# Transformer block with multi-head attention and capacity-limited expert feed-forward

A Trainium2 kernel in raw Bass, and a series of changes to it. Each change is traced through the code, then its result is given.

Each engine runs its own instruction stream, and counting semaphores order them. The PE loops over the experts through `ps` banks 0 and 1 (hidden products) and 2 and 3 (output products), while the scalar engine, the DVE and the pool engine split operands into high and low parts and the sync engine moves weights and rows. Between expert steps, `first_max` sends scores of head groups 0 and 1 through banks 4 and 5, and the DVE reduces them into `negm`; two passes per expert give 16, which is 8 per group. Attention then runs group by group: `max_scores` prepares the maxima of the next pair in banks 0 to 3, `turn_max` transposes maxima in bank 7, the scalar engine copies them to `mrow`, and `load_max` places them in `stack`. The pool engine adds the bias and the gathered expert rows to `acc`, and the DVE adds the projected attention.

## The inputs

The reference program's inputs, by name, type and shape:

~~~text
L0_attn_hidden_states: float32 [4, 512, 256]
L0_attn_Wqkv_w: float32 [768, 256]
L0_attn_Wqkv_b: float32 [768]
L0_attn_out_w: float32 [256, 256]
L0_attn_out_b: float32 [256]
L0_ffn_gate_weight: float32 [8, 256]
L0_ffn_wi: float32 [8, 256, 1024]
L0_ffn_wo: float32 [8, 1024, 256]
~~~

## The kernel

This version passes the check below. Parts that the changes do not touch are left out, as marked.

~~~python
from contextlib import ExitStack
import concourse.bass as bass
from concourse import mybir
F32 = mybir.dt.float32
F32R = mybir.dt.float32r
BF16 = mybir.dt.bfloat16
I32 = mybir.dt.int32
ALU = mybir.AluOpType
ACT = mybir.ActivationFunctionType
AX_X = mybir.AxisListType.X
P = 128
Q_TERMS = (0, 0, 1, 1, 0, 2)
K_TERMS = (0, 1, 0, 1, 2, 0)
def before(index, limit):
    return index < limit if isinstance(index, int) else True
def after(index, limit):
    return index > limit if isinstance(index, int) else True
def transformer_block(nc, x_in, wqkv_in, bqkv_in, wo_in, bo_in, gate_in, wi_in, wout_in, out):
    B, S, D = x_in.shape
    T = B * S
    NT = T // P
    TB = S // P
    KT = D // P
    H = 16
    HD = D // H
    E, _, FF = wi_in.shape
    CAP = int(1.25 * T / E)
    CAP += CAP % 2
    FT = FF // P
    HALF = FT // 2
    SLOTS = E * CAP
    EPS = 1e-5
    SCALE = float(HD) ** -0.5
    NTERM = len(Q_TERMS)
    MAX_ROW = NTERM * HD
    ROWS = MAX_ROW + 2
    HG = 4
    GROUPS = B * H // HG
    PAIRS = GROUPS // 2
    GPB = H // HG
    ROW_TILES = [(r, min(P, CAP - r)) for r in range(0, CAP, P)]
    VG = D + E
    QK_TILES = 2 * KT
    RING = 3
    XT_BANKS = (0, 4)
    STACK = H * S
    assert S == 4 * P and D == 2 * P and FT == 8 and len(ROW_TILES) == 3 and GPB == 4 and HG * HD * 2 == P
    ctx = ExitStack()
    with ctx:
        def sem(name):
            return ctx.enter_context(nc.semaphore(name))
        base = (nc.sbuf_base + 31) // 32 * 32
        ARENA = 206 * 1024
        ctx.enter_context(nc.sbuf_tensor("arena", [P, ARENA // 4], F32))
# ... lines 55 to 66 left out
        def new(name, shape, dtype):
            return place(name, shape, dtype)[0]
# ... lines 69 to 158 left out
        ps = ctx.enter_context(nc.psum_tensor("ps", [P, 8, 512], F32))
        parts_d = nc.dram_tensor("parts_scratch", [B, 2, 3, D, S], BF16).ap()
        xd_d = nc.dram_tensor("slots_scratch", [SLOTS + T, D], F32).ap()
        yd_d = nc.dram_tensor("expert_rows_scratch", [SLOTS, D], F32).ap()
# ... lines 163 to 179 left out
        w_lo = [sem(f"w_lo{k}") for k in range(4)]
        s_yhalf = sem("s_yhalf")
        d_xd0 = sem("d_xd0")
        d_xd, s_xdT, s_xdh, s_xdl = sem("d_xd"), sem("s_xdT"), sem("s_xdh"), sem("s_xdl")
        s_h, s_gelu, s_gh, s_gl = sem("s_h"), sem("s_gelu"), sem("s_gh"), sem("s_gl")
        s_y, s_yT, s_yb, s_yr, d_y = sem("s_y"), sem("s_yT"), sem("s_yb"), sem("s_yr"), sem("d_y")
        d_gather = [sem(f"d_gather{b}") for b in range(B)]
        s_wy, s_comb = sem("s_wy"), sem("s_comb")
        d_stack = sem("d_stack")
        s_vz, s_vslot = sem("s_vz"), sem("s_vslot")
        s_smax, s_red, s_mhi, s_msplit = sem("s_smax"), sem("s_red"), sem("s_mhi"), sem("s_msplit")
        s_mT, s_mev = sem("s_mT"), sem("s_mev")
        d_mrow = [sem("d_mrow0"), sem("d_mrow1")]
        s_st, s_exp, s_pv, s_po = sem("s_st"), sem("s_exp"), sem("s_pv"), sem("s_po")
# ... lines 194 to 196 left out
        def piece(k, wi_t, wo_t):
            half = k % 2
            if k < 2:
                return wi_t[:, :, half * HALF * P:(half + 1) * HALF * P]
            return wo_t[:, half * HALF:(half + 1) * HALF, :]
# ... lines 202 to 205 left out
        N_QK = B * QK_TILES
        def stack_at(pair, is_k):
            p4 = pair % 4
            return p4 * 2 * HG * S + (p4 // 2) * STACK + (STACK if is_k else 0)
        def wait_used(eng, k, e):
            if k < 2:
                eng.wait_ge(s_h, FT * e + HALF * (k + 1))
            else:
                eng.wait_ge(s_yhalf if k == 2 else s_y, e + 1)
        LOADS_W, LOADS_SMALL = 4, 1
        STACK_LOADS = 2 * NTERM + 1
        block = ctx.enter_context(nc.Block())
        @block.sync
        def _(sp):
            for b in range(B):
                sp.dma_start(acc[:, b * TB:(b + 1) * TB, :], x_tiles[b]).then_inc(d_x[b], 16)
            def load_piece(k, e):
                if after(e, 0):
                    sp.wait_ge(w_lo[k], e)
                if k < 2:
                    src = wi_flat[:, bass.ds(e * KT, KT), (k % 2) * HALF * P:(k % 2 + 1) * HALF * P]
                else:
                    src = wout_flat[:, bass.ds(e * FT + (k % 2) * HALF, HALF), :]
                sp.dma_start(piece(k, raw_wi, raw_wo), src).then_inc(d_raw[k], 16)
            def load_rows(e):
                sp.wait_ge(s_xdT, e)
                sp.dma_start(xd[:, 0:2, :], xd_d[bass.ds(e * CAP, 2 * P), :].rearrange("(t p) d -> p t d", p=P)
                             ).then_inc(d_xd, 16)
                sp.dma_start(xd[0:CAP - 2 * P, 2, :], xd_d[bass.ds(e * CAP + 2 * P, CAP - 2 * P), :]).then_inc(d_xd, 16)
            def store_rows(e):
                sp.wait_ge(s_yr, 2 * e + 2)
                sp.dma_start(yd_d[bass.ds(e * CAP, 2 * P), :].rearrange("(t p) d -> p t d", p=P), y_rows[:, 0:2, :]
                             ).then_inc(d_y, 16)
                sp.dma_start(yd_d[bass.ds(e * CAP + 2 * P, CAP - 2 * P), :], y_rows[0:CAP - 2 * P, 2, :]).then_inc(d_y, 16)
            def load_stack(b):
                for which, terms in enumerate((Q_TERMS, K_TERMS)):
                    for r, part in enumerate(terms):
                        at = (b % 2) * 2 * STACK + which * STACK
                        dst = stack[r * HD:(r + 1) * HD, at:at + STACK].rearrange("p (h s) -> p h s", s=S)
                        src = parts_d[b, which, part].rearrange("(h d) s -> d h s", d=HD)
                        sp.dma_start(dst, src).then_inc(d_stack, 16)
                at = (b % 2) * 2 * STACK + STACK
                sp.dma_start(stack[MAX_ROW:ROWS, at:at + STACK].rearrange("r (n c) -> r n c", c=P),
                             onesb[0:2, :].unsqueeze(1).to_broadcast([2, STACK // P, P])).then_inc(d_stack, 16)
            sp.wait_ge(d_x[B - 1], 16)
            for k in (0, 1, 2, 3):
                load_piece(k, 0)
            for n in range(N_QK):
                b, m = divmod(n, QK_TILES)
                sp.wait_ge(s_lo, n + 1)
                dst = parts_d[b, m // KT].rearrange("c (m p) s -> p c m s", p=P)[:, :, m % KT, :]
                sp.dma_start(dst, parts[:, n % RING, :, :]).then_inc(d_parts[n % RING], 16)
            load_piece(0, 1)
            load_piece(1, 1)
            load_rows(1)
            for n in range(RING):
                sp.wait_ge(d_parts[n], 16 * ((N_QK - n + RING - 1) // RING))
            load_stack(0)
            def expert(e):
                if before(e, E - 2):
                    load_rows(e + 2)
                if after(e, 0):
                    store_rows(e - 1)
                if before(e, E - 1):
                    load_piece(2, e + 1)
                    load_piece(3, e + 1)
                if before(e, E - 2):
                    load_piece(0, e + 2)
                    load_piece(1, e + 2)
            expert(0)
            with sp.Fori(1, E - 2) as e:
                expert(e)
            expert(E - 2)
            expert(E - 1)
            def load_max(g, hg):
                sp.wait_ge(s_mev, g + 1)
                at = (g // GPB % 2) * 2 * STACK + hg * HG * S
                for r in range(2):
                    dst = stack[MAX_ROW + r:MAX_ROW + r + 1, at:at + HG * S].rearrange("r (c t) -> r c t", t=P)
                    sp.dma_start(dst, mrow[16 * r:16 * r + 16, g % 2, :]).then_inc(d_mrow[g % 2], 16)
            load_max(0, 0)
            store_rows(E - 1)
            for b in range(B):
                for hg in range(GPB):
                    g = GPB * b + hg + 1
                    if g < GROUPS:
                        load_max(g, g % GPB)
                    if g == 1:
                        wait_used(sp, 3, E - 1)
                        sp.wait_ge(d_stack, 16 * STACK_LOADS)
                        load_stack(1)
                    if hg == 3 and b + 2 < B:
                        sp.wait_ge(s_exp, 16 * GPB * (b + 1) + 2)
                        sp.wait_ge(d_stack, 16 * STACK_LOADS * (b + 2))
                        load_stack(b + 2)
                    if hg == 2 and b > 0:
                        sp.wait_ge(s_acc, GPB * b + 2)
                        sp.dma_start(out_tiles[b - 1], acc[:, (b - 1) * TB:b * TB, :]).then_inc(d_out, 16)
            sp.wait_ge(s_acc, GPB * B + 2)
            sp.dma_start(out_tiles[B - 1], acc[:, (B - 1) * TB:, :]).then_inc(d_out, 16)
            sp.wait_ge(d_out, 16 * B)
        @block.gpsimd
        def _(pool):
            pool.memset(ident[:], 0.0).then_inc(s_pool, 1)
            pool.memset(identb[:], 0.0).then_inc(s_pool, 1)
            pool.memset(earlier[:], 1.0).then_inc(s_pool, 1)
            pool.wait_ge(s_pool, 3)
# ... lines 313 to 327 left out
            pool.dma_start(xd_d[0:SLOTS, :].rearrange("(p r) d -> p r d", r=per),
                           zeros[:, :].unsqueeze(1).to_broadcast([P, per, D])).then_inc(d_zero, 16)
            pool.wait_ge(s_wTh, 6)
            pool.memset(bvb[:], 1.0).then_inc(s_pool, 1)
            pool.wait_ge(s_pool, 5)
            for kt in range(KT):
                pool.tensor_scalar(bvb[:, kt, :], bvb[:, kt, :], b_cols[:, QK_TILES + kt:QK_TILES + kt + 1], None, ALU.mult).then_inc(s_bvb, 1)
            pool.wait_ge(s_bvb, KT)
            pool.tensor_copy(bvb_h[:], bvb[:]).then_inc(s_bvb, 1)
            pool.wait_ge(s_bvb, KT + 1)
            pool.tensor_tensor(bvb_l[:], bvb[:], bvb_h[:].bitcast(F32), ALU.subtract).then_inc(s_bvb, 1)
            pool.wait_ge(d_zero, 16)
            pool.wait_ge(s_index, 1)
            for t in range(NT):
                pool.indirect_dma_start(out=xd_d, out_offset=bass.IndirectOffsetOnAxis(ap=to_slot[:, t:t + 1], axis=0),
                                        in_=xn[:, t, :], in_offset=None).then_inc(d_scatter, 16)
            def split_low(k, e):
                pool.wait_ge(w_hi[k], e + 1)
                pool.tensor_tensor(piece(k, wi_l, wo_l), piece(k, raw_wi, raw_wo), piece(k, wi_h, wo_h).bitcast(F32),
                                   ALU.subtract).then_inc(w_lo[k], 1)
            pool.wait_ge(d_scatter, 16 * NT)
            pool.dma_start(xd[:, 0:2, :], xd_d[0:2 * P, :].rearrange("(t p) d -> p t d", p=P)).then_inc(d_xd0, 16)
            pool.dma_start(xd[0:CAP - 2 * P, 2, :], xd_d[2 * P:CAP, :]).then_inc(d_xd0, 16)
            split_low(2, 0)
            def expert(e):
                split_low(3, e)
                if before(e, E - 1):
                    split_low(2, e + 1)
            def add_bias(b):
                tiles = slice(b * TB, (b + 1) * TB)
                pool.tensor_tensor(acc[:, tiles, :], acc[:, tiles, :], bias[:, :].unsqueeze(1).to_broadcast([P, TB, D]),
                                   ALU.add).then_inc(s_xb, 1)
            def copy_v(pair, u):
                g = 2 * pair + u
                if after(g, 1):
                    pool.wait_ge(s_pv, TB * g - TB)
                src = vg[:, bass.ds(pair // 2 * TB, TB), bass.ds(pair % 2 * 2 * HG * HD + u * HG * HD, HG * HD)]
                pool.tensor_copy(vslot[:, u, :, :, 0:HD], src.rearrange("p t (j c) -> p t j c", j=HG)
                                 ).then_inc(s_vslot, 1)
            expert(0)
            pool.wait_ge(s_qk, N_QK)
            pool.memset(vslot[:], 0.0).then_inc(s_vz, 1)
            pool.wait_ge(s_bias, 1)
            add_bias(0)
            add_bias(1)
            with pool.Fori(1, E - 1) as e:
                expert(e)
            pool.memset(vslot[:, :, :, :, HD:HD + 1], 1.0).then_inc(s_vz, 1)
            add_bias(2)
            expert(E - 1)
            pool.wait_ge(s_vz, 2)
            copy_v(0, 0)
            copy_v(0, 1)
            add_bias(3)
            pool.wait_ge(s_index, 3)
            pool.wait_ge(d_y, 32 * E)
            def gather(b):
                for t in range(b * TB, (b + 1) * TB):
                    pool.indirect_dma_start(out=y_tok[:, t, :], out_offset=None, in_=yd_d,
                                            in_offset=bass.IndirectOffsetOnAxis(ap=from_slot[:, t:t + 1], axis=0)
                                            ).then_inc(d_gather[b], 16)
            pool.wait_ge(s_xb, B)
            gather(0)
            for b in range(B):
                if b + 1 < B:
                    gather(b + 1)
                tiles = slice(b * TB, (b + 1) * TB)
                pool.wait_ge(d_gather[b], 16 * TB)
                pool.tensor_tensor(y_tok[:, tiles, :], y_tok[:, tiles, :],
                                   weight[:, tiles].unsqueeze(2).to_broadcast([P, TB, D]), ALU.mult).then_inc(s_wy, 1)
                pool.wait_ge(s_wy, b + 1)
                pool.tensor_tensor(acc[:, tiles, :], acc[:, tiles, :], y_tok[:, tiles, :], ALU.add).then_inc(s_comb, 1)
                if b == 0:
                    copy_v(1, 0)
                    copy_v(1, 1)
            with pool.Fori(2, PAIRS) as p:
                copy_v(p, 0)
                copy_v(p, 1)
        @block.scalar
        def _(act):
            act.dma_start(w_rows[:], wqkv_in.rearrange("(m p) d -> p m d", p=P)).then_inc(d_w, 16)
            act.dma_start(wo_rows[:], wo_in.rearrange("(m p) d -> p m d", p=P)).then_inc(d_w, 16)
            act.dma_start(gate_rows[:], gate_in).then_inc(d_w, 16)
            act.dma_start(b_rows[:], bqkv_in.rearrange("(m p) -> m p", p=P)).then_inc(d_w, 16)
            act.dma_start(bias[:], bo_in.rearrange("(a d) -> a d", a=1).to_broadcast([P, D])).then_inc(d_small, 16)
            def weight_banks():
                for kt in range(KT):
                    yield wT_h[:, kt, 0:512], ps[:, 2 + kt, :]
                for kt in range(KT):
                    yield wT_h[:, kt, 512:512 + VG], ps[:, 4 + kt, 0:VG]
                yield woT_h[:], ps[:, 6, :].rearrange("p (k d) -> p k d", k=KT)
                yield b_cols[:], ps[:, 7, 0:3 * KT]
            def root(b):
                act.wait_ge(s_var, b + 1)
                act.activation(vare[:, b, :], vare[:, b, :], ACT.Sqrt).then_inc(s_root, 1)
            root(0)
            root(1)
            for n, (dst, src) in enumerate(weight_banks()):
                act.wait_ge(s_wT, n + 1)
                act.activation(dst, src, ACT.Copy).then_inc(s_wTh, 1)
            def split_high(k, e):
                act.wait_ge(d_raw[k], 16 * e + 16)
                if after(e, 0):
                    wait_used(act, k, e - 1)
                act.activation(piece(k, wi_h, wo_h), piece(k, raw_wi, raw_wo), ACT.Copy).then_inc(w_hi[k], 1)
            for b in range(B):
                if b + 2 < B:
                    root(b + 2)
                act.wait_ge(s_xT, b + 1)
                act.activation(xT_h[:, b, :, :], ps[:, XT_BANKS[b % 2]:XT_BANKS[b % 2] + 2, :], ACT.Copy).then_inc(s_xTh, 1)
                for t in range(b * TB, (b + 1) * TB):
                    act.wait_ge(s_v, t + 1)
# ... lines 440 to 443 left out
            def middle_part(n):
                act.wait_ge(s_r, n + 1)
                act.activation(parts[:, n % RING, 1, :], qkr[:, n % 2, :], ACT.Copy).then_inc(s_mid, 1)
# ... lines 447 to 462 left out
            def rows_high(e):
                act.wait_ge(s_xdT, e + 1)
                if after(e, 0):
                    wait_used(act, 1, e - 1)
                act.activation(xdT_h[:], ps[:, 4:6, 0:CAP], ACT.Copy).then_inc(s_xdh, 1)
            def turn_max(g, u):
                act.wait_ge(s_mT, g + 1)
                act.activation(mrow[:, u, :], ps[0:32, 7, 0:P // 2].bitcast(BF16), ACT.Copy).then_inc(s_mev, 1)
            def gelu(e, i):
                n = FT * e + i
                act.wait_ge(s_h, n + 1)
                if after(n, 1):
                    act.wait_ge(s_gl, n - 1)
                act.activation(g32[:, i % 2, :], ps[:, i % 2, 0:CAP], ACT.Gelu).then_inc(s_gelu, 1)
            def expert(e):
                for i in range(FT):
                    gelu(e, i)
                    if i == 1:
                        split_high(3, e)
                    if i == 5 and before(e, E - 1):
                        split_high(0, e + 1)
                if before(e, E - 1):
                    split_high(1, e + 1)
                    rows_high(e + 1)
                    split_high(2, e + 1)
                else:
                    turn_max(0, 0)
                act.wait_ge(s_y, e + 1)
                if after(e, 0):
                    act.wait_ge(s_yb, e)
                act.activation(yT[:], ps[:, 2:4, 0:CAP], ACT.Copy).then_inc(s_yT, 1)
            rows_high(0)
            expert(0)
            with act.Fori(1, E - 1) as e:
                expert(e)
            expert(E - 1)
            def take_out(g, u):
                act.wait_ge(s_pv, TB * g + TB)
                if after(g, 1):
                    act.wait_ge(s_pt, g - 1)
                act.activation(poT[:, u, :], ps[:, 6, :], ACT.Copy).then_inc(s_po, 1)
            def context_high(q):
                act.wait_ge(s_cT, q + 1)
                act.activation(ctxT_h[:], ps[:, 7, :], ACT.Copy).then_inc(s_cTh, 1)
            def group(p, u):
                g = 2 * p + u
                for st in range(TB):
                    if after(g, 0):
                        act.wait_ge(s_pv, TB * g + st + 1 - TB)
                    for j in range(HG):
                        n = 16 * g + HG * st + j
                        act.wait_ge(s_st, n + 1)
                        act.activation(probs[:, st, j, :], ps[:, 4 + j % 2, :], ACT.Exp, scale=SCALE
                                       ).then_inc(s_exp, 1)
                    if st == 0 and after(g, 0):
                        take_out(g - 1, 1 - u)
                    if st == 1 and (u == 0 or before(p, PAIRS - 1)):
                        turn_max(g + 1, 1 - u)
                if u == 0 and after(p, 0):
                    context_high(p - 1)
            act.sem_inc(s_exp, 2)
            act.wait_ge(s_gl, FT * E)
            wait_used(act, 3, E - 1)
            group(0, 0)
            group(0, 1)
            with act.Fori(1, PAIRS - 1) as p:
                group(p, 0)
                group(p, 1)
# ... lines 531 to 535 left out
        def _(dve):
            ln, route = [0], [0]
            def chain(counter, semaphore, instruction):
                instruction.then_inc(semaphore, 1)
                counter[0] += 1
                dve.wait_ge(semaphore, counter[0])
            def statistics(b):
# ... lines 543 to 548 left out
                chain(ln, s_ln, last)
                dve.tensor_scalar(vare[:, b, :], mv[:, b, :, 1], EPS, None, ALU.add).then_inc(s_var, 1)
            def normalise_tokens(b):
                dve.wait_ge(s_root, b + 1)
                chain(ln, s_ln, dve.reciprocal(rstd[:, b, :], vare[:, b, :]))
                for t in range(TB):
                    last = dve.tensor_scalar(xn[:, b * TB + t, :], acc[:, b * TB + t, :], mv[:, b, t, 0:1],
                                             rstd[:, b, t:t + 1], ALU.subtract, ALU.mult)
                last.then_inc(s_xn, 1)
            def weight_banks():
                for kt in range(KT):
                    yield wT_l[:, kt, 0:512], ps[:, 2 + kt, :], wT_h[:, kt, 0:512]
                for kt in range(KT):
                    yield wT_l[:, kt, 512:512 + VG], ps[:, 4 + kt, 0:VG], wT_h[:, kt, 512:512 + VG]
                yield woT_l[:], ps[:, 6, :].rearrange("p (k d) -> p k d", k=KT), woT_h[:]
# ... lines 564 to 588 left out
            def per_tile(column):
                return column[:].unsqueeze(2).to_broadcast([P, NT, E])
            def per_expert(row):
                return row[:, :].unsqueeze(1).to_broadcast([P, NT, E])
# ... lines 593 to 613 left out
            def weights_of_tokens():
                chain(route, s_route, dve.tensor_scalar(keep[:], c_b[:], float(CAP), None, ALU.is_lt))
                dve.tensor_tensor(from_slot[:], c_c[:], keep[:], ALU.mult).then_inc(s_index, 1)
                dve.wait_ge(s_exp8, 1)
                chain(route, s_route, dve.tensor_reduce(c_a[:], t_b[:], AX_X, ALU.add))
                chain(route, s_route, dve.reciprocal(weight[:], c_a[:]))
                dve.tensor_tensor(weight[:], weight[:], keep[:], ALU.mult).then_inc(s_index, 1)
            def split_low(k, e):
                dve.wait_ge(w_hi[k], e + 1)
                dve.tensor_tensor(piece(k, wi_l, wo_l), piece(k, raw_wi, raw_wo), piece(k, wi_h, wo_h).bitcast(F32),
                                  ALU.subtract).then_inc(w_lo[k], 1)
            def low_part(n):
                dve.wait_ge(s_mid, n + 1)
                dve.tensor_tensor(parts[:, n % RING, 2, :], qkr[:, n % 2, :], parts[:, n % RING, 1, :], ALU.subtract
                                  ).then_inc(s_lo, 1)
# ... lines 629 to 645 left out
            def reduce_max(g, u, c):
                dve.wait_ge(s_smax, 8 * g + c + 1)
                col = c // 2 * TB + c % 2 * 2
                dve.tensor_reduce(negm[:, u, col:col + 2], ps[:, 2 * (c % 2):2 * (c % 2) + 2, :], AX_X, ALU.max,
                                  negate=True).then_inc(s_red, 1)
            def split_max(g, u):
                dve.wait_ge(s_red, 8 * g + 8)
                if after(g, 1):
                    dve.wait_ge(s_mT, g - 1)
                dve.tensor_copy(mpart[:, u, 0, :], negm[:, u, :]).then_inc(s_mhi, 1)
                dve.wait_ge(s_mhi, g + 1)
                dve.tensor_tensor(mpart[:, u, 1, :], negm[:, u, :], mpart[:, u, 0, :], ALU.subtract
                                  ).then_inc(s_msplit, 1)
            def first_max(e, half):
                dve.wait_ge(s_smax, 2 * e + half + 1)
                dve.tensor_reduce(negm[:].rearrange("p u c -> p (u c)")[:, bass.ds(e * TB + 2 * half, 2)], ps[:, 4:6, :], AX_X, ALU.max, negate=True
                                  ).then_inc(s_red, 1)
            def rows_low(e):
                dve.wait_ge(s_xdh, e + 1)
                dve.tensor_tensor(xdT_l[:], ps[:, 4:6, 0:CAP], xdT_h[:].bitcast(F32), ALU.subtract
                                  ).then_inc(s_xdl, 1)
            def rows_back(e):
                dve.wait_ge(s_yb, e + 1)
                if after(e, 0):
                    dve.wait_ge(d_y, 32 * e)
                dve.tensor_copy(y_rows[:, 0:2, :], ps[:, 6, :].rearrange("p (t d) -> p t d", d=D)).then_inc(s_yr, 1)
                dve.tensor_copy(y_rows[0:CAP - 2 * P, 2, :], ps[0:CAP - 2 * P, 7, 0:D]).then_inc(s_yr, 1)
            def expert(e):
                for i in range(FT):
                    n = FT * e + i
                    dve.wait_ge(s_gelu, n + 1)
                    if i % HALF == 0 and after(e, 0):
                        wait_used(dve, 2 + i // HALF, e - 1)
                    dve.tensor_copy(gh[:, i, :], g32[:, i % 2, :]).then_inc(s_gh, 1)
                    dve.wait_ge(s_gh, n + 1)
                    dve.tensor_tensor(gl[:, i, :], g32[:, i % 2, :], gh[:, i, :].bitcast(F32), ALU.subtract
                                      ).then_inc(s_gl, 1)
                    if i == 3 and after(e, 0):
                        rows_back(e - 1)
                    if i == 6 and before(e, E - 1):
                        split_low(0, e + 1)
                if before(e, E - 1):
                    split_low(1, e + 1)
                    rows_low(e + 1)
                first_max(e, 0)
                first_max(e, 1)
            rows_low(0)
            expert(0)
            with dve.Fori(1, E - 1) as e:
                expert(e)
            split_max(0, 0)
            expert(E - 1)
            rows_back(E - 1)
            dve.sem_inc(s_acc, 2)
            def normalise(g, u):
                dve.wait_ge(s_pt, g + 1)
                rows = ps[:, 7, :].rearrange("p (i j c) -> p i j c", i=TB, j=HG)
                dve.reciprocal(rsum[:, u], rows[:, :, :, HD]).then_inc(s_rs, 1)
                dve.wait_ge(s_rs, g + 1)
                dst = ctx_sb[:, :, u * HG * HD:(u + 1) * HG * HD].rearrange("p i (j c) -> p i j c", j=HG)
                dve.tensor_tensor(dst, rows[:, :, :, 0:HD], rsum[:, u].unsqueeze(3).to_broadcast([P, TB, HG, HD]),
                                  ALU.mult).then_inc(s_ctx, 1)
            def context_low(q):
                dve.wait_ge(s_cTh, q + 1)
                dve.tensor_tensor(ctxT_l[:], ps[:, 7, :], ctxT_h[:].bitcast(F32), ALU.subtract).then_inc(s_cTl, 1)
            def accumulate(q, half):
                dve.wait_ge(s_op, 2 * q + half + 1)
                dve.wait_ge(s_comb, q // 2 + 1)
                tiles = acc[:, bass.ds(q // 2 * TB + 2 * half, 2), :]
                dve.tensor_tensor(tiles, ps[:, 7, :].rearrange("p (i d) -> p i d", i=2), tiles, ALU.add
                                  ).then_inc(s_acc, 1)
            def group(p, u):
                g = 2 * p + u
                more = before(p, PAIRS - 1)
                for st in range(TB):
                    if more:
                        reduce_max(g + 2, u, 2 * st)
                        reduce_max(g + 2, u, 2 * st + 1)
                    if st == 0 and u == 1 and after(p, 0):
                        accumulate(p - 1, 0)
                    if st == 2 and after(g, 0):
                        normalise(g - 1, 1 - u)
                if more:
                    split_max(g + 2, u)
                if u == 0 and after(p, 0):
                    context_low(p - 1)
                if u == 1 and after(p, 0):
                    accumulate(p - 1, 1)
            split_max(1, 1)
            group(0, 0)
            group(0, 1)
            with dve.Fori(1, PAIRS - 1) as p:
                group(p, 0)
                group(p, 1)
            group(PAIRS - 1, 0)
            group(PAIRS - 1, 1)
            normalise(GROUPS - 1, 1)
            context_low(PAIRS - 1)
# ... lines 744 to 746 left out
        def _(pe):
            pe.wait_ge(s_const, 4)
            pe.wait_ge(d_w, 16 * LOADS_W)
            def turn(dst, src, identity):
                return pe.transpose(dst, src, identity)
            def product(dst, w_parts, x_parts, first, last):
                (wh, wl), (xh, xl) = w_parts, x_parts
                pe.matmul(dst, wh, xh, start=first, stop=False)
                pe.matmul(dst, wl, xh, start=False, stop=False)
                return pe.matmul(dst, wh, xl, start=False, stop=last)
# ... lines 757 to 761 left out
            for kt in range(KT):
                k = slice(kt * P, (kt + 1) * P)
                for m in range(2):
                    turn(ps[:, 4 + kt, m * P:(m + 1) * P], w_rows[:, 4 + m, k], ident[:])
                turn(ps[:, 4 + kt, 2 * P:2 * P + E], gate_rows[:, k], ident[0:E, 0:E]).then_inc(s_wT, 1)
            for kt in range(KT):
                for m in range(KT):
                    last = turn(ps[:, 6, kt * D + m * P:kt * D + (m + 1) * P], wo_rows[:, m, kt * P:(kt + 1) * P], ident[:])
            last.then_inc(s_wT, 1)
            turn(ps[:, 7, 0:3 * KT], b_rows[:], ident[0:3 * KT, 0:3 * KT]).then_inc(s_wT, 1)
            def turn_tokens(b):
                pe.wait_ge(s_xn, b + 1)
# ... lines 774 to 801 left out
            def count():
                pe.wait_ge(s_oneh, 1)
                pe.matmul(ps[:, 6, 256:256 + P], hot, onesb[:], start=True, stop=True).then_inc(s_count, 1)
            def rank():
                pe.wait_ge(s_countb, 1)
                pe.wait_ge(s_mask, 5)
                pe.matmul(ps[:, 6, 0:NT * E], earlier[:], hot, start=True, stop=False)
                pe.matmul(ps[:, 6, 0:NT * E], countsb[:], tiles_before[:], start=False, stop=True).then_inc(s_rank, 1)
            for n in range(N_QK):
                b, m = divmod(n, QK_TILES)
# ... lines 812 to 819 left out
                for kt in range(KT):
                    col = slice(m * P, (m + 1) * P)
                    last = product(ps[:, 4 + n % 2, :], (wT_h[:, kt, col], wT_l[:, kt, col]),
                                   (xT_h[:, b, kt, :], xT_l[:, b, kt, :]), kt == 0, kt == KT - 1)
                last.then_inc(s_qk, 1)
            def turn_max(g, u):
                pe.wait_ge(s_msplit, g + 1)
                turn(ps[0:2 * HG * TB, 7, 0:P // 2].bitcast(BF16), mpart[:, u].rearrange("p r c -> p (r c)"), identb[:]
                     ).then_inc(s_mT, 1)
            def first_max(e, half):
                if half:
                    pe.wait_ge(s_red, 2 * e + 1)
                elif before(e, E - 1):
                    pe.wait_ge(s_xdl, e + 2)
                for i in range(2):
                    last = pe.matmul(ps[:, 4 + i, :], stack[0:MAX_ROW, bass.ds(e * S + (2 * half + i) * P, P)],
                                     stack[0:MAX_ROW, bass.ds(e * S + STACK, S)], start=True, stop=True)
                last.then_inc(s_smax, 1)
            def turn_rows(e):
                if after(e, 0):
                    pe.wait_ge(d_xd, 32 * e)
                else:
                    pe.wait_ge(d_xd0, 32)
                if after(e, 1):
                    pe.wait_ge(s_red, 2 * e - 2)
                elif after(e, 0):
                    pe.wait_ge(s_xdl, 1)
                for kt in range(KT):
                    for r, (at, rows) in enumerate(ROW_TILES):
                        last = turn(ps[:, 4 + kt, at:at + rows], xd[0:rows, r, kt * P:(kt + 1) * P], ident[0:rows, 0:rows])
                last.then_inc(s_xdT, 1)
            def turn_back(e):
                pe.wait_ge(s_yT, e + 1)
                if after(e, 0):
                    pe.wait_ge(s_yr, 2 * e)
                for r, (at, rows) in enumerate(ROW_TILES):
                    for kt in range(KT):
                        to = r % 2 * D + kt * P
                        last = turn(ps[0:rows, 6 + r // 2, to:to + P], yT[:, kt, at:at + rows], ident[:])
                last.then_inc(s_yb, 1)
            def expert(e):
                for i in range(FT):
                    n = FT * e + i
                    if i % HALF == 0:
                        pe.wait_ge(w_lo[i // HALF], e + 1)
                    if i == 0:
                        pe.wait_ge(s_xdl, e + 1)
                    if after(n, 1):
                        pe.wait_ge(s_gelu, n - 1)
                    for kt in range(KT):
                        col = slice(i * P, (i + 1) * P)
                        last = product(ps[:, i % 2, 0:CAP], (wi_h[:, kt, col], wi_l[:, kt, col]),
                                       (xdT_h[:, kt, :], xdT_l[:, kt, :]), kt == 0, kt == KT - 1)
                    last.then_inc(s_h, 1)
                    if i == 6 and not before(e, E - 1):
                        pe.wait_ge(s_yr, 2 * E - 2)
                        turn_max(0, 0)
                    if i == 2 and after(e, 0):
                        turn_back(e - 1)
                    if i == 5 and before(e, E - 1):
                        turn_rows(e + 1)
                if after(e, 0):
                    pe.wait_ge(s_yT, e)
                for i in range(FT):
                    if i % HALF == 0:
                        pe.wait_ge(w_lo[2 + i // HALF], e + 1)
                    pe.wait_ge(s_gl, FT * e + i + 1)
                    for m in range(KT):
                        col = slice(m * P, (m + 1) * P)
                        last = product(ps[:, 2 + m, 0:CAP], (wo_h[:, i, col], wo_l[:, i, col]),
                                       (gh[:, i, :], gl[:, i, :]), i == 0, i == FT - 1)
                    if i == HALF - 1:
                        last.then_inc(s_yhalf, 1)
                    if i == FT - 1:
                        last.then_inc(s_y, 1)
                    if i in (4, 7):
                        if not after(e, 0) and i == 4:
                            pe.wait_ge(d_stack, 16 * STACK_LOADS)
                        first_max(e, i // 7)
            pe.wait_ge(s_qkf, N_QK)
            pe.wait_ge(s_vg, NT)
            turn_rows(0)
            expert(0)
            with pe.Fori(1, E - 1) as e:
                expert(e)
            expert(E - 1)
            pe.wait_ge(s_mev, 1)
            turn_back(E - 1)
            pe.wait_ge(s_gelu, FT * E)
            pe.wait_ge(s_yT, E)
            pe.wait_ge(s_red, 2 * E)
            pe.wait_ge(s_yr, 2 * E)
            woT_hf, woT_lf = (m[:].rearrange("p k d -> p (k d)") for m in (woT_h, woT_l))
            def max_scores(p, u, c):
                n = 8 * (2 * p + u) + c
                if after(n, 1):
                    pe.wait_ge(s_red, n - 1)
                at = (u * HG + c // 2) * S
                for i in range(2):
                    col = at + (c % 2 * 2 + i) * P
                    last = pe.matmul(ps[:, 2 * (c % 2) + i, :], stack[0:MAX_ROW, bass.ds(stack_at(p, False) + col, P)],
                                     stack[0:MAX_ROW, bass.ds(stack_at(p, True) + at, S)], start=True, stop=True)
                last.then_inc(s_smax, 1)
            def scores(p, u, st, j):
                n = 16 * (2 * p + u) + HG * st + j
                pe.wait_ge(s_exp, n + 1)
                at = (u * HG + j) * S
                pe.matmul(ps[:, 4 + j % 2, :], stack[0:ROWS, bass.ds(stack_at(p, True) + at + st * P, P)],
                          stack[0:ROWS, bass.ds(stack_at(p, False) + at, S)], start=True, stop=True).then_inc(s_st, 1)
            def weigh(g, u, st):
                pe.wait_ge(s_exp, 16 * g + HG * st + HG + 2)
                if st == 0:
                    pe.wait_ge(s_vslot, g + 1)
# ... lines 933 to 938 left out
            def turn_out(g, u):
                pe.wait_ge(s_po, g + 1)
                for i in range(TB):
                    last = turn(ps[:, 7, i * P:(i + 1) * P], poT[:, u, i * P:(i + 1) * P], ident[:])
                last.then_inc(s_pt, 1)
            def turn_context(q):
                pe.wait_ge(s_ctx, 2 * q + 2)
                for i in range(TB):
                    last = turn(ps[:, 7, i * P:(i + 1) * P], ctx_sb[:, i, :], ident[:])
                last.then_inc(s_cT, 1)
            def project(q, half):
                rows = bass.ds(q % 2 * D, D)
                for i in range(2):
                    col = slice((2 * half + i) * P, (2 * half + i + 1) * P)
                    last = product(ps[:, 7, i * D:(i + 1) * D], (ctxT_h[:, col], ctxT_l[:, col]),
                                   (woT_hf[:, rows], woT_lf[:, rows]), True, True)
                last.then_inc(s_op, 1)
            def group(p, u):
                g = 2 * p + u
                more = before(p, PAIRS - 1)
                if more and u == 0:
                    pe.wait_ge(d_stack, 16 * STACK_LOADS * ((p + 1) // 2 + 1))
                pe.wait_ge(d_mrow[u], 32 * p + 32)
                for st in range(TB):
                    for j in range(HG):
                        scores(p, u, st, j)
                        if j % 2 and more:
                            max_scores(p + 1, u, 2 * st + j // 2)
                        if j == 1:
                            if st:
                                weigh(g, u, st - 1)
                            elif after(g, 0):
                                weigh(g - 1, 1 - u, TB - 1)
                    if st == 0 and u == 1 and after(p, 0):
                        pe.wait_ge(s_cTh, p)
                        pe.wait_ge(s_cTl, p)
                        project(p - 1, 0)
                    if st == 1 and (u == 0 or more):
                        pe.wait_ge(s_mev, g + 1)
                        if after(g, 1):
                            pe.wait_ge(s_ctx, g - 1)
                        if after(p, 0):
                            pe.wait_ge(s_acc, 2 * p + u)
                        turn_max(g + 1, 1 - u)
                    if st == 2 and after(g, 0):
                        if u == 0 or more:
                            pe.wait_ge(s_mev, g + 2)
                        else:
                            pe.wait_ge(s_acc, 2 * p + 1)
                        turn_out(g - 1, 1 - u)
                    if st == 3 and u == 0 and after(p, 0):
                        turn_context(p - 1)
                    if st == 3 and u == 1 and after(p, 0):
                        pe.wait_ge(s_ctx, g)
                        project(p - 1, 1)
            group(0, 0)
            group(0, 1)
            with pe.Fori(1, PAIRS - 1) as p:
                group(p, 0)
                group(p, 1)
            group(PAIRS - 1, 0)
            group(PAIRS - 1, 1)
            weigh(GROUPS - 1, 1, TB - 1)
            pe.wait_ge(s_acc, 2 * PAIRS)
            turn_out(GROUPS - 1, 1)
            turn_context(PAIRS - 1)
            pe.wait_ge(s_cTh, PAIRS)
            pe.wait_ge(s_cTl, PAIRS)
            project(PAIRS - 1, 0)
            pe.wait_ge(s_acc, 2 * PAIRS + 1)
            project(PAIRS - 1, 1)
_INS = ["L0_attn_hidden_states", "L0_attn_Wqkv_w", "L0_attn_Wqkv_b", "L0_attn_out_w", "L0_attn_out_b",
        "L0_ffn_gate_weight", "L0_ffn_wi", "L0_ffn_wo"]
def kernel(**inputs):
# ... lines 1013 to 1018 left out
    for name in _INS:
        a = _np.ascontiguousarray(inputs[name])
        arrays[f"in_{name}"] = a
        args.append(nc.dram_tensor(f"in_{name}", a.shape, _mybir.dt.from_np(a.dtype), kind="ExternalInput").ap())
    shape = arrays["in_" + _INS[0]].shape
    args.append(nc.dram_tensor("out_0", shape, _mybir.dt.float32, kind="ExternalOutput").ap())
# ... lines 1025 to 1028 left out
~~~

## The check

Each version is built for the chip and then run in the instruction-level simulator with its race detector on. The run must end, and the outputs must be finite and agree with the reference within bounds. A version can fail by a data race (a PSUM bank conflict among them), a semaphore race, a deadlock, NaN or inf, wrong values, a read of memory that it has not written, or a refusal by the build. The simulator fills memory that was never written with NaN and refuses most reads of bytes that still belong to an earlier tile.

## Change 1, to the kernel above

~~~diff
--- before.py
+++ after.py
@@ -183,8 +183,7 @@
         d_xd, s_xdT, s_xdh, s_xdl = sem("d_xd"), sem("s_xdT"), sem("s_xdh"), sem("s_xdl")
         s_h, s_gelu, s_gh, s_gl = sem("s_h"), sem("s_gelu"), sem("s_gh"), sem("s_gl")
         s_y, s_yT, s_yb, s_yr, d_y = sem("s_y"), sem("s_yT"), sem("s_yb"), sem("s_yr"), sem("d_y")
-        d_gather = [sem(f"d_gather{b}") for b in range(B)]
-        s_wy, s_comb = sem("s_wy"), sem("s_comb")
+        d_gather, s_wy, s_comb = sem("d_gather"), sem("s_wy"), sem("s_comb")
         d_stack = sem("d_stack")
         s_vz, s_vslot = sem("s_vz"), sem("s_vslot")
         s_smax, s_red, s_mhi, s_msplit = sem("s_smax"), sem("s_red"), sem("s_mhi"), sem("s_msplit")
@@ -353,10 +352,19 @@
                 split_low(3, e)
                 if before(e, E - 1):
                     split_low(2, e + 1)
-            def add_bias(b):
-                tiles = slice(b * TB, (b + 1) * TB)
-                pool.tensor_tensor(acc[:, tiles, :], acc[:, tiles, :], bias[:, :].unsqueeze(1).to_broadcast([P, TB, D]),
-                                   ALU.add).then_inc(s_xb, 1)
+            with pool.Fori(0, E - 1) as e:
+                expert(e)
+            expert(E - 1)
+            pool.wait_ge(s_bias, 1)
+            for b in range(B):
+                t0 = b * TB
+                pool.tensor_tensor(acc[:, t0:t0 + TB, :], acc[:, t0:t0 + TB, :],
+                                   bias[:, :].unsqueeze(1).to_broadcast([P, TB, D]), ALU.add).then_inc(s_xb, 1)
+            pool.wait_ge(s_qk, N_QK)
+            pool.wait_ge(s_bias, 1)
+            pool.memset(vslot[:], 0.0).then_inc(s_vz, 1)
+            pool.wait_ge(s_vz, 1)
+            pool.memset(vslot[:, :, :, :, HD:HD + 1], 1.0).then_inc(s_vz, 1)
             def copy_v(pair, u):
                 g = 2 * pair + u
                 if after(g, 1):
@@ -364,43 +372,24 @@
                 src = vg[:, bass.ds(pair // 2 * TB, TB), bass.ds(pair % 2 * 2 * HG * HD + u * HG * HD, HG * HD)]
                 pool.tensor_copy(vslot[:, u, :, :, 0:HD], src.rearrange("p t (j c) -> p t j c", j=HG)
                                  ).then_inc(s_vslot, 1)
-            expert(0)
-            pool.wait_ge(s_qk, N_QK)
-            pool.memset(vslot[:], 0.0).then_inc(s_vz, 1)
-            pool.wait_ge(s_bias, 1)
-            add_bias(0)
-            add_bias(1)
-            with pool.Fori(1, E - 1) as e:
-                expert(e)
-            pool.memset(vslot[:, :, :, :, HD:HD + 1], 1.0).then_inc(s_vz, 1)
-            add_bias(2)
-            expert(E - 1)
             pool.wait_ge(s_vz, 2)
             copy_v(0, 0)
             copy_v(0, 1)
-            add_bias(3)
             pool.wait_ge(s_index, 3)
             pool.wait_ge(d_y, 32 * E)
-            def gather(b):
-                for t in range(b * TB, (b + 1) * TB):
-                    pool.indirect_dma_start(out=y_tok[:, t, :], out_offset=None, in_=yd_d,
-                                            in_offset=bass.IndirectOffsetOnAxis(ap=from_slot[:, t:t + 1], axis=0)
-                                            ).then_inc(d_gather[b], 16)
+            for t in range(NT):
+                pool.indirect_dma_start(out=y_tok[:, t, :], out_offset=None, in_=yd_d,
+                                        in_offset=bass.IndirectOffsetOnAxis(ap=from_slot[:, t:t + 1], axis=0)
+                                        ).then_inc(d_gather, 16)
+            pool.wait_ge(d_gather, 16 * NT)
             pool.wait_ge(s_xb, B)
-            gather(0)
             for b in range(B):
-                if b + 1 < B:
-                    gather(b + 1)
                 tiles = slice(b * TB, (b + 1) * TB)
-                pool.wait_ge(d_gather[b], 16 * TB)
                 pool.tensor_tensor(y_tok[:, tiles, :], y_tok[:, tiles, :],
                                    weight[:, tiles].unsqueeze(2).to_broadcast([P, TB, D]), ALU.mult).then_inc(s_wy, 1)
                 pool.wait_ge(s_wy, b + 1)
                 pool.tensor_tensor(acc[:, tiles, :], acc[:, tiles, :], y_tok[:, tiles, :], ALU.add).then_inc(s_comb, 1)
-                if b == 0:
-                    copy_v(1, 0)
-                    copy_v(1, 1)
-            with pool.Fori(2, PAIRS) as p:
+            with pool.Fori(1, PAIRS) as p:
                 copy_v(p, 0)
                 copy_v(p, 1)
         @block.scalar
@@ -710,7 +699,6 @@
                 dve.tensor_tensor(ctxT_l[:], ps[:, 7, :], ctxT_h[:].bitcast(F32), ALU.subtract).then_inc(s_cTl, 1)
             def accumulate(q, half):
                 dve.wait_ge(s_op, 2 * q + half + 1)
-                dve.wait_ge(s_comb, q // 2 + 1)
                 tiles = acc[:, bass.ds(q // 2 * TB + 2 * half, 2), :]
                 dve.tensor_tensor(tiles, ps[:, 7, :].rearrange("p (i d) -> p i d", i=2), tiles, ALU.add
                                   ).then_inc(s_acc, 1)
@@ -734,6 +722,7 @@
             split_max(1, 1)
             group(0, 0)
             group(0, 1)
+            dve.wait_ge(s_comb, B)
             with dve.Fori(1, PAIRS - 1) as p:
                 group(p, 0)
                 group(p, 1)
@@ -890,12 +879,11 @@
                                        (gh[:, i, :], gl[:, i, :]), i == 0, i == FT - 1)
                     if i == HALF - 1:
                         last.then_inc(s_yhalf, 1)
-                    if i == FT - 1:
-                        last.then_inc(s_y, 1)
-                    if i in (4, 7):
-                        if not after(e, 0) and i == 4:
+                    if i in (3, 6):
+                        if not after(e, 0) and i == 3:
                             pe.wait_ge(d_stack, 16 * STACK_LOADS)
-                        first_max(e, i // 7)
+                        first_max(e, i // 6)
+                last.then_inc(s_y, 1)
             pe.wait_ge(s_qkf, N_QK)
             pe.wait_ge(s_vg, NT)
             turn_rows(0)
~~~

The change gathers on one `d_gather`, moves the bias adds and `vslot` fills after the experts, moves the later `copy_v` calls and the `s_comb` wait, and runs the PE's `first_max` one step earlier. Two things are to be checked: whether every wait of `first_max` at `i in (3, 6)` is met without the later `s_y`, and whether `s_comb` reaches `B` without work behind the DVE's wait.

Except in the last expert, `first_max(e, 0)` waits on `s_xdl` at `e + 2`. The DVE's `rows_low(e + 1)` gives it after the scalar engine's `rows_high(e + 1)`, which follows `turn_rows(e + 1)` at hidden step 5. On the scalar queue `rows_high(e + 1)` stands before `split_high(2, e + 1)` and before the wait on `s_y`. `first_max(e, 1)` waits on `s_red` at `2 * e + 1`, from the DVE's `first_max(e, 0)`, which waits only on `s_smax`. In expert 0, `d_stack` comes from `load_stack(0)`, issued before the sync engine's `expert(0)`. No wait at steps 3 and 6 needs this expert's `s_y`.

`dve.wait_ge(s_comb, B)` follows `group(0, 1)`. The pool engine first needs `d_y` at `32 * E`, which ends with `store_rows(E - 1)`; its `s_yr` comes from `rows_back(E - 1)`, before both DVE groups. The preceding `load_max(0, 0)` needs `s_mev` at 1, given inside the scalar engine's last expert. `d_gather` is awaited only at its full `16 * NT`. Of the `copy_v` calls, only `copy_v(0, 0)` and `copy_v(0, 1)` stand before the combine, and both skip the `s_pv` wait. `accumulate` is first called with `p` of 1, so every `accumulate` follows the count `B`.

Verdict: it passes the check.

Result: the version passed the check.

## Change 2, on top of change 1

~~~diff
--- before.py
+++ after.py
@@ -276,6 +276,10 @@
                 expert(e)
             expert(E - 2)
             expert(E - 1)
+            store_rows(E - 1)
+            wait_used(sp, 3, E - 1)
+            sp.wait_ge(d_stack, 16 * STACK_LOADS)
+            load_stack(1)
             def load_max(g, hg):
                 sp.wait_ge(s_mev, g + 1)
                 at = (g // GPB % 2) * 2 * STACK + hg * HG * S
@@ -283,16 +287,11 @@
                     dst = stack[MAX_ROW + r:MAX_ROW + r + 1, at:at + HG * S].rearrange("r (c t) -> r c t", t=P)
                     sp.dma_start(dst, mrow[16 * r:16 * r + 16, g % 2, :]).then_inc(d_mrow[g % 2], 16)
             load_max(0, 0)
-            store_rows(E - 1)
             for b in range(B):
                 for hg in range(GPB):
                     g = GPB * b + hg + 1
                     if g < GROUPS:
                         load_max(g, g % GPB)
-                    if g == 1:
-                        wait_used(sp, 3, E - 1)
-                        sp.wait_ge(d_stack, 16 * STACK_LOADS)
-                        load_stack(1)
                     if hg == 3 and b + 2 < B:
                         sp.wait_ge(s_exp, 16 * GPB * (b + 1) + 2)
                         sp.wait_ge(d_stack, 16 * STACK_LOADS * (b + 2))
@@ -669,6 +668,8 @@
                     dve.wait_ge(s_gh, n + 1)
                     dve.tensor_tensor(gl[:, i, :], g32[:, i % 2, :], gh[:, i, :].bitcast(F32), ALU.subtract
                                       ).then_inc(s_gl, 1)
+                    if i in (1, 4):
+                        first_max(e, i // 4)
                     if i == 3 and after(e, 0):
                         rows_back(e - 1)
                     if i == 6 and before(e, E - 1):
@@ -676,8 +677,6 @@
                 if before(e, E - 1):
                     split_low(1, e + 1)
                     rows_low(e + 1)
-                first_max(e, 0)
-                first_max(e, 1)
             rows_low(0)
             expert(0)
             with dve.Fori(1, E - 1) as e:
@@ -686,6 +685,19 @@
             expert(E - 1)
             rows_back(E - 1)
             dve.sem_inc(s_acc, 2)
+            def reduce_max(g, u, c):
+                dve.wait_ge(s_smax, 8 * g + c + 1)
+                col = c // 2 * TB + c % 2 * 2
+                dve.tensor_reduce(negm[:, u, col:col + 2], ps[:, 2 * (c % 2):2 * (c % 2) + 2, :], AX_X, ALU.max,
+                                  negate=True).then_inc(s_red, 1)
+            def split_max(g, u):
+                dve.wait_ge(s_red, 8 * g + 8)
+                if after(g, 1):
+                    dve.wait_ge(s_mT, g - 1)
+                dve.tensor_copy(mpart[:, u, 0, :], negm[:, u, :]).then_inc(s_mhi, 1)
+                dve.wait_ge(s_mhi, g + 1)
+                dve.tensor_tensor(mpart[:, u, 1, :], negm[:, u, :], mpart[:, u, 0, :], ALU.subtract
+                                  ).then_inc(s_msplit, 1)
             def normalise(g, u):
                 dve.wait_ge(s_pt, g + 1)
                 rows = ps[:, 7, :].rearrange("p (i j c) -> p i j c", i=TB, j=HG)
@@ -719,7 +731,10 @@
                     context_low(p - 1)
                 if u == 1 and after(p, 0):
                     accumulate(p - 1, 1)
-            split_max(1, 1)
+            for g in range(2):
+                for c in range(8):
+                    reduce_max(g, g, c)
+                split_max(g, g)
             group(0, 0)
             group(0, 1)
             dve.wait_ge(s_comb, B)
@@ -816,10 +831,8 @@
                 turn(ps[0:2 * HG * TB, 7, 0:P // 2].bitcast(BF16), mpart[:, u].rearrange("p r c -> p (r c)"), identb[:]
                      ).then_inc(s_mT, 1)
             def first_max(e, half):
-                if half:
-                    pe.wait_ge(s_red, 2 * e + 1)
-                elif before(e, E - 1):
-                    pe.wait_ge(s_xdl, e + 2)
+                if after(e, 0) or half:
+                    pe.wait_ge(s_red, 2 * e + half)
                 for i in range(2):
                     last = pe.matmul(ps[:, 4 + i, :], stack[0:MAX_ROW, bass.ds(e * S + (2 * half + i) * P, P)],
                                      stack[0:MAX_ROW, bass.ds(e * S + STACK, S)], start=True, stop=True)
@@ -829,10 +842,8 @@
                     pe.wait_ge(d_xd, 32 * e)
                 else:
                     pe.wait_ge(d_xd0, 32)
-                if after(e, 1):
-                    pe.wait_ge(s_red, 2 * e - 2)
-                elif after(e, 0):
-                    pe.wait_ge(s_xdl, 1)
+                if after(e, 0):
+                    pe.wait_ge(s_red, 2 * e)
                 for kt in range(KT):
                     for r, (at, rows) in enumerate(ROW_TILES):
                         last = turn(ps[:, 4 + kt, at:at + rows], xd[0:rows, r, kt * P:(kt + 1) * P], ident[0:rows, 0:rows])
@@ -860,6 +871,10 @@
                         last = product(ps[:, i % 2, 0:CAP], (wi_h[:, kt, col], wi_l[:, kt, col]),
                                        (xdT_h[:, kt, :], xdT_l[:, kt, :]), kt == 0, kt == KT - 1)
                     last.then_inc(s_h, 1)
+                    if i in (1, 3):
+                        if not after(e, 0):
+                            pe.wait_ge(d_stack, 16 * STACK_LOADS)
+                        first_max(e, i // 3)
                     if i == 6 and not before(e, E - 1):
                         pe.wait_ge(s_yr, 2 * E - 2)
                         turn_max(0, 0)
@@ -879,10 +894,6 @@
                                        (gh[:, i, :], gl[:, i, :]), i == 0, i == FT - 1)
                     if i == HALF - 1:
                         last.then_inc(s_yhalf, 1)
-                    if i in (3, 6):
-                        if not after(e, 0) and i == 3:
-                            pe.wait_ge(d_stack, 16 * STACK_LOADS)
-                        first_max(e, i // 6)
                 last.then_inc(s_y, 1)
             pe.wait_ge(s_qkf, N_QK)
             pe.wait_ge(s_vg, NT)
~~~

The change moves `first_max` into the hidden-layer loop, issues the last row store and `load_stack(1)` earlier, and adds DVE `reduce_max` and `split_max` calls for groups 0 and 1. Two things are to be checked: whether each added `reduce_max` finds its own group's scores in `ps` banks 0 to 3 under `s_smax`, and whether `s_red`, `s_mhi` and `s_msplit` still count one pass per group.

The PE calls `max_scores` only with `p + 1`, so no instruction puts scores of groups 0 and 1 into banks 0 to 3. Those scores pass through banks 4 and 5 in `first_max`, which raises `s_smax` to 16. The added `reduce_max` calls wait for 1 to 16, all met. They reduce what earlier steps left there, among it the last expert's hidden and output products. The maxima are wrong, but values are compared only after the run.

`first_max` has also raised `s_red` to 16. The added `split_max(0, 0)` asks `dve.wait_ge(s_red, 8 * g + 8)` for 8, met before its eight reduces start. Its `tensor_copy` reads `negm[:, u, :]`, sixteen columns, beginning with columns 0 and 1 from `reduce_max(0, 0, 0)`, and none of the eight writes is awaited. The Trainium skill, page "VectorE: DVE Perf Modes", states that the drain after each DVE op does not make a same-engine read after a write safe.

`s_mhi` at 1 was likewise given by the `split_max(0, 0)` kept before `expert(E - 1)`, so the subtract is unordered too, but it follows the copy on its queue. `s_msplit` counts 3 for two groups. The copy races on `negm`.

Verdict: it fails with a data race.

Result: the version failed with a data race.

~~~text
RaceCondition: Single-core race (core 0)
READ(negm_76) without proper synchronization with prior op WRITE(negm_76) which is DVE instruction #317, but this READ is only synchronized with DVE instructions through #314.
Prior Instruction I-1769 : DVE TensorReduce wait:S[s_smax]>=1 out=[dt.float32@negm_76_set:[[32, 128], [1, 2]]] in=[dt.float32@ps_set:[[4096, 128], [512, 2], [1, 512]]] op=AluOpType.max axis=AxisListType.X negate=True  update:S[s_red]++1
Current Instruction I-1785 : DVE TensorCopy wait:S[s_red]>=8 out=[dt.bfloat16@mpart_77_set:[[64, 128], [1, 16]]] in=[dt.float32@negm_76_set:[[32, 128], [1, 16]]]  update:S[s_mhi]++1
~~~

## Change 3, on top of change 1

~~~diff
--- before.py
+++ after.py
@@ -276,6 +276,10 @@
                 expert(e)
             expert(E - 2)
             expert(E - 1)
+            store_rows(E - 1)
+            wait_used(sp, 3, E - 1)
+            sp.wait_ge(d_stack, 16 * STACK_LOADS)
+            load_stack(1)
             def load_max(g, hg):
                 sp.wait_ge(s_mev, g + 1)
                 at = (g // GPB % 2) * 2 * STACK + hg * HG * S
@@ -283,16 +287,11 @@
                     dst = stack[MAX_ROW + r:MAX_ROW + r + 1, at:at + HG * S].rearrange("r (c t) -> r c t", t=P)
                     sp.dma_start(dst, mrow[16 * r:16 * r + 16, g % 2, :]).then_inc(d_mrow[g % 2], 16)
             load_max(0, 0)
-            store_rows(E - 1)
             for b in range(B):
                 for hg in range(GPB):
                     g = GPB * b + hg + 1
                     if g < GROUPS:
                         load_max(g, g % GPB)
-                    if g == 1:
-                        wait_used(sp, 3, E - 1)
-                        sp.wait_ge(d_stack, 16 * STACK_LOADS)
-                        load_stack(1)
                     if hg == 3 and b + 2 < B:
                         sp.wait_ge(s_exp, 16 * GPB * (b + 1) + 2)
                         sp.wait_ge(d_stack, 16 * STACK_LOADS * (b + 2))
@@ -669,6 +668,8 @@
                     dve.wait_ge(s_gh, n + 1)
                     dve.tensor_tensor(gl[:, i, :], g32[:, i % 2, :], gh[:, i, :].bitcast(F32), ALU.subtract
                                       ).then_inc(s_gl, 1)
+                    if i in (1, 4):
+                        first_max(e, i // 4)
                     if i == 3 and after(e, 0):
                         rows_back(e - 1)
                     if i == 6 and before(e, E - 1):
@@ -676,8 +677,6 @@
                 if before(e, E - 1):
                     split_low(1, e + 1)
                     rows_low(e + 1)
-                first_max(e, 0)
-                first_max(e, 1)
             rows_low(0)
             expert(0)
             with dve.Fori(1, E - 1) as e:
@@ -816,10 +815,8 @@
                 turn(ps[0:2 * HG * TB, 7, 0:P // 2].bitcast(BF16), mpart[:, u].rearrange("p r c -> p (r c)"), identb[:]
                      ).then_inc(s_mT, 1)
             def first_max(e, half):
-                if half:
-                    pe.wait_ge(s_red, 2 * e + 1)
-                elif before(e, E - 1):
-                    pe.wait_ge(s_xdl, e + 2)
+                if after(e, 0) or half:
+                    pe.wait_ge(s_red, 2 * e + half)
                 for i in range(2):
                     last = pe.matmul(ps[:, 4 + i, :], stack[0:MAX_ROW, bass.ds(e * S + (2 * half + i) * P, P)],
                                      stack[0:MAX_ROW, bass.ds(e * S + STACK, S)], start=True, stop=True)
@@ -829,10 +826,8 @@
                     pe.wait_ge(d_xd, 32 * e)
                 else:
                     pe.wait_ge(d_xd0, 32)
-                if after(e, 1):
-                    pe.wait_ge(s_red, 2 * e - 2)
-                elif after(e, 0):
-                    pe.wait_ge(s_xdl, 1)
+                if after(e, 0):
+                    pe.wait_ge(s_red, 2 * e)
                 for kt in range(KT):
                     for r, (at, rows) in enumerate(ROW_TILES):
                         last = turn(ps[:, 4 + kt, at:at + rows], xd[0:rows, r, kt * P:(kt + 1) * P], ident[0:rows, 0:rows])
@@ -860,6 +855,10 @@
                         last = product(ps[:, i % 2, 0:CAP], (wi_h[:, kt, col], wi_l[:, kt, col]),
                                        (xdT_h[:, kt, :], xdT_l[:, kt, :]), kt == 0, kt == KT - 1)
                     last.then_inc(s_h, 1)
+                    if i in (1, 3):
+                        if not after(e, 0):
+                            pe.wait_ge(d_stack, 16 * STACK_LOADS)
+                        first_max(e, i // 3)
                     if i == 6 and not before(e, E - 1):
                         pe.wait_ge(s_yr, 2 * E - 2)
                         turn_max(0, 0)
@@ -879,10 +878,6 @@
                                        (gh[:, i, :], gl[:, i, :]), i == 0, i == FT - 1)
                     if i == HALF - 1:
                         last.then_inc(s_yhalf, 1)
-                    if i in (3, 6):
-                        if not after(e, 0) and i == 3:
-                            pe.wait_ge(d_stack, 16 * STACK_LOADS)
-                        first_max(e, i // 6)
                 last.then_inc(s_y, 1)
             pe.wait_ge(s_qkf, N_QK)
             pe.wait_ge(s_vg, NT)
~~~

The change moves `first_max` on PE and DVE into the hidden-layer loop with new `s_red` waits, and puts `store_rows(E - 1)` and `load_stack(1)` ahead of `load_max(0, 0)`. Two things are to be checked: whether `ps` banks 4 and 5 are fully read before `first_max` or `turn_rows` overwrites them, and whether the sync queue reaches `load_max(0, 0)` without needing work that waits on `d_mrow`.

At hidden step 0 the PE waits on `s_xdl` at `e + 1`, so `rows_low(e)`, itself behind `rows_high(e)` through `s_xdh`, has read banks 4 and 5 before `first_max(e, 0)` at step 1. `first_max(e, 1)` at step 3 waits on `s_red` at `2 * e + 1`, the first half's reduce. `turn_rows(e + 1)` at step 5 waits for `2 * (e + 1)`, both halves. The DVE reduces after its steps 1 and 4, which need the PE's hidden products of steps 1 and 4 and the scores of steps 1 and 3, all earlier on the PE queue than each wait they serve. The DVE's `rows_back(e - 1)` at its step 3 needs `turn_back(e - 1)` at the PE's step 2, which is also earlier. In expert 0, `load_stack(0)` is issued before the sync engine's `expert(0)`. Every read precedes its overwrite.

Ahead of `load_max(0, 0)` the sync queue now needs `s_yr` at `2 * E`, `s_y` at `E` and `d_stack` at `16 * STACK_LOADS`. `s_yr` comes from `rows_back(E - 1)` after the PE's `turn_back(E - 1)`, which needs `s_mev` at 1 from the scalar engine's last expert. `d_mrow` is awaited only inside the PE's `group`, after `turn_back(E - 1)`, so no circle forms. `load_stack(1)` keeps both of its waits, and `s_y` at `E` follows the last expert's products.

Verdict: it passes the check.

Result: the version passed the check.
